# Graph attention layer: normalise, project, score, softmax over neighbours, residual

A Trainium2 kernel in raw Bass, and a series of changes to it. Each change is traced through the code, then its result is given.

The first phase takes batches of 16 row tiles: VectorE computes the row statistics, ScalarE applies normalisation and ReLU, TensorE transposes and projects, and each row's projection and attention score go to a DRAM table. TensorE also packs eight blocks of each adjacency row into bit-weighted sums, from which VectorE extracts up to 16 neighbour columns per row with `max`, `max_index` and bit operations. The second phase walks the row tiles with `steps`: TensorE lays the edges out in 640 slots, GpSimd gathers their table rows, and the softmax and weighted sum run over the slots before the residual is added. Tiles that hold more edges than this path can carry are recomputed densely at the end. Semaphores whose values count tiles order the engines, and explicit `v.drain()` calls order VectorE with itself.

## The inputs

The reference program's inputs, by name, type and shape:

~~~text
x: float32 [8192, 256]
adj: int32 [8192, 8192]
L0_gnn_W: float32 [256, 256]
L0_gnn_b: float32 [256]
L0_gnn_a: float32 [256, 1]
~~~

## The kernel

This version passes the check below.

~~~python
import concourse.bass as bass
from concourse import mybir
from contextlib import ExitStack
def gnn_layer(nc: bass.Bass, x: bass.AP, adj: bass.AP, W: bass.AP, b: bass.AP, a: bass.AP, out: bass.AP):
    f32, bf16, i32, u32 = mybir.dt.float32, mybir.dt.bfloat16, mybir.dt.int32, mybir.dt.uint32
    ALU, ACT, AX = mybir.AluOpType, mybir.ActivationFunctionType, mybir.AxisListType
    P = 128
    N, D = x.shape
    T = N // P
    DK = D // P
    HALF = N // 2
    NBLK = 8
    BW = N // NBLK
    BANK = 512
    NB = BW // BANK
    NCH = 4
    CW = BW // NCH
    NF = NCH * 8
    K = 16
    NG = 5
    CAP = NG * P
    LW = K + 2
    TW = D + 2
    ONE, E = D, D + 1
    NEG = -1e30
    EPS = 1e-5
    BATCH = 16
    NBATCH = T // BATCH
    QUAD = 4
    LAG = 2 * NBATCH
    GB = 8
    EXPMASK, MANT, EBIAS = 0x7F800000, 23, 127
    table = nc.dram_tensor("table", (N, TW), f32, kind="Internal").ap()
    erow = nc.dram_tensor("erow", (T, P), f32, kind="Internal").ap()
    x_b = x.rearrange("(n i p) d -> n p i d", p=P, i=BATCH)
    x_t = x.rearrange("(t p) d -> t p d", p=P)
    out_t = out.rearrange("(t p) d -> t p d", p=P)
    adj_t = adj.rearrange("(t p) (h c) -> t h p c", p=P, h=2)
    table_q = table.rearrange("(q i p) c -> q p i c", p=P, i=QUAD)
    table_g = table.rearrange("(g i p) c -> g p i c", p=P, i=GB)
    with ExitStack() as ctx:
        def sb(name, shape, dt):
            return ctx.enter_context(nc.sbuf_tensor(name, shape, dt))
        def ps(name, shape, dt=f32):
            return ctx.enter_context(nc.psum_tensor(name, shape, dt))
        def sem(name):
            return ctx.enter_context(nc.semaphore(name))
        ident = sb("ident", [P, P], f32)
        shifts = sb("shifts", [P, NBLK, P], bf16)
        ones = sb("ones", [P, P], f32)
        base = sb("base", [P, NCH, 8], f32)
        w_sb = sb("w_sb", [P, DK, D], f32)
        bias = sb("bias", [P, D], f32)
        avec = sb("avec", [P, D], f32)
        adj_sb = sb("adj_sb", [P, 2, 2, HALF], i32)
        mask = sb("mask", [P, 2, 2, HALF], bf16)
        halfdeg = sb("halfdeg", [P, 2, T], f32)
        deg = sb("deg", [P, T], f32)
        found = sb("found", [P, T], f32)
        vals = sb("vals", [P, 2, NF], f32)
        pos = sb("pos", [P, NF], u32)
        expo = sb("expo", [P, 2, NF], i32)
        col = sb("col", [P, NF], f32)
        key = sb("key", [P, 2, NF], f32)
        key2 = sb("key2", [P, 2 * NF], f32)
        top = sb("top", [P, K], f32)
        junk16 = sb("junk16", [P, K], f32)
        lists = sb("lists", [P, T, LW], f32)
        upto = sb("upto", [P, P], f32)
        place = sb("place", [P, CAP], f32)
        nth = sb("nth", [P, NG, K], f32)
        number = sb("number", [P, P], f32)
        ends = sb("ends", [P, 1], f32)
        begun = sb("begun", [P, CAP], f32)
        band = sb("band", [P, 2, CAP], f32)
        which = sb("which", [P, 2, NG, K], f32)
        edge = sb("edge", [P, NG, K], f32)
        ekey = sb("ekey", [P, NG], f32)
        idx = sb("idx", [P, 2, NG], u32)
        owner = sb("owner", [P, 2, NG], f32)
        slots = sb("slots", [P, 2, NG, TW], f32)
        back = sb("back", [P, 2, NG, P], f32)
        pen = sb("pen", [P, K], f32)
        which_e = sb("which_e", [P, 2, NG, K], f32)
        sc = sb("sc", [P, K], f32)
        rmax = sb("rmax", [P, 1], f32)
        nmax = sb("nmax", [P, 1], f32)
        arg = sb("arg", [P, NG], f32)
        wt = sb("wt", [P, 2, NG], f32)
        wback = sb("wback", [P, 2, NG, P], f32)
        dmax = sb("dmax", [P, 1], f32)
        rden = sb("rden", [P, 1], f32)
        xt = sb("xt", [P, 2, D], f32)
        ot = sb("ot", [P, 2, D], f32)
        xb = sb("xb", [P, 2, BATCH * D], f32)
        xrows = xb[:, :, :].rearrange("p b (i d) -> p b i d", d=D)
        stats = sb("stats", [P, BATCH, 6], f32)
        msum = sb("msum", [P, BATCH], f32)
        mdif = sb("mdif", [P, BATCH], f32)
        var = sb("var", [P, BATCH], f32)
        std = sb("std", [P, BATCH], f32)
        rstd = sb("rstd", [P, BATCH], f32)
        nmr = sb("nmr", [P, BATCH], f32)
        h = sb("h", [P, 2, D], f32)
        hT = sb("hT", [P, 2, D], f32)
        zb = sb("zb", [P, 2, D], f32)
        th = sb("th", [P, 2, D], f32)
        junk = sb("junk", [P, D], f32)
        stage = sb("stage", [P, 2, QUAD, TW], f32)
        hsum = sb("hsum", [P, 2, QUAD], f32)
        escore = sb("escore", [P, 2, QUAD], f32)
        epen = sb("epen", [P, 2, QUAD], f32)
        escores = sb("escores", [P, T], f32)
        lost = sb("lost", [P, 2, T], f32)
        tover = sb("tover", [1, T], f32)
        den = sb("den", [P, 1], f32)
        tord = sb("tord", [1, T], f32)
        tflag = sb("tflag", [1, T], f32)
        tkey = sb("tkey", [1, T], f32)
        tlist = sb("tlist", [1, T], f32)
        tiles = sb("tiles", [1, T], i32)
        nflag = sb("nflag", [1, 1], f32)
        ntiles = sb("ntiles", [1, 1], i32)
        eT = sb("eT", [T, P], f32)
        packed = [[ps(f"packed{p}{n}", [P, BANK]) for n in range(NB)] for p in range(2)]
        pT = [ps(f"pT{p}", [P, BANK]) for p in range(2)]
        pz = [ps(f"pz{p}", [P, BANK]) for p in range(2)]
        acc = pT
        found_at = pz[0][:, 0:NG * LW].rearrange("p (g w) -> p g w", w=LW)
        es = pz[1][:, 0:K]
        end = pz[0][:, NG * LW:NG * LW + 1]
        nmax_at = pz[1][:, 2 * K:2 * K + NG]
        consts = sem("consts")
        gconst = sem("gconst")
        params_in = sem("params_in")
        x_in = [sem(f"x_in{p}") for p in range(2)]
        var_ready = sem("var_ready")
        std_ready = sem("std_ready")
        rstd_ready = sem("rstd_ready")
        h_ready = [sem(f"h_ready{p}") for p in range(2)]
        hT_psum = [sem(f"hT_psum{p}") for p in range(2)]
        hT_ready = [sem(f"hT_ready{p}") for p in range(2)]
        z_psum = [sem(f"z_psum{p}") for p in range(2)]
        z_staged = [sem(f"z_staged{p}") for p in range(2)]
        zb_ready = [sem(f"zb_ready{p}") for p in range(2)]
        th_ready = [sem(f"th_ready{p}") for p in range(2)]
        dotted = [sem(f"dotted{p}") for p in range(2)]
        staged = sem("staged")
        stored = sem("stored")
        stage_free = [sem(f"stage_free{p}") for p in range(2)]
        adj_in = [[sem(f"adj_in{p}{i}") for i in range(2)] for p in range(2)]
        adj_free = [[sem(f"adj_free{p}{i}") for i in range(2)] for p in range(2)]
        mask_free = [[sem(f"mask_free{p}{i}") for i in range(2)] for p in range(2)]
        packed_free = [sem(f"packed_free{p}") for p in range(2)]
        idx_ready = sem("idx_ready")
        gathering = sem("gathering")
        gathered = [sem(f"gathered{p}") for p in range(2)]
        back_ready = sem("back_ready")
        which_e_ready = sem("which_e_ready")
        es_ready = sem("es_ready")
        nmax_ready = sem("nmax_ready")
        nmax_at_ready = sem("nmax_at_ready")
        arg_ready = sem("arg_ready")
        wt_ready = sem("wt_ready")
        wback_ready = sem("wback_ready")
        acc_ready = sem("acc_ready")
        band_ready = sem("band_ready")
        found_at_ready = sem("found_at_ready")
        end_ready = sem("end_ready")
        end_used = sem("end_used")
        xt_in = [sem(f"xt_in{p}") for p in range(2)]
        ot_ready = sem("ot_ready")
        ot_out = [sem(f"ot_out{p}") for p in range(2)]
        lost_ready = sem("lost_ready")
        lost_psum = sem("lost_psum")
        list_ready = sem("list_ready")
        et_psum = sem("et_psum")
        et_ready = sem("et_ready")
        erow_out = sem("erow_out")
        g_adj = sem("g_adj")
        g_e = sem("g_e")
        g_x = sem("g_x")
        g_table = [sem(f"g_table{p}") for p in range(2)]
        g_nmax = sem("g_nmax")
        g_w = sem("g_w")
        g_tr = [sem(f"g_tr{p}") for p in range(2)]
        g_wT = [sem(f"g_wT{p}") for p in range(2)]
        g_mm = [sem(f"g_mm{p}") for p in range(2)]
        g_acc = sem("g_acc")
        g_ot = sem("g_ot")
        g_out = sem("g_out")
        g_stored = sem("g_stored")
        g_mask_i = adj_sb[:, 0, :, :].rearrange("p h c -> p (h c)")
        g_mask_f = g_mask_i.bitcast(f32)
        g_w_f = adj_sb[:, 1, :, :].rearrange("p h c -> p (h c)").bitcast(f32)
        g_tab = [xb[:, p, 0:GB * TW].rearrange("p (i c) -> p i c", c=TW) for p in range(2)]
        g_wTs = [wback[:, p, 0:4, :].rearrange("p k c -> p (k c)") for p in range(2)]
        NL = T // GB
        NQ = T // 4
        NCONST = 10 + NBLK
        block = ctx.enter_context(nc.Block())
        def steps(engine, step, scans):
            full = scans // 2
            for k in range(2):
                for par in range(2):
                    step(k, par, first=(k + par == 0))
            with engine.Fori(2, full) as k:
                step(k, 0)
                step(k, 1)
            if scans % 2:
                step(full, 0)
                step(full, 1, scanning=False)
                full += 1
            with engine.Fori(full, T // 2 - 2) as k:
                step(k, 0, scanning=False)
                step(k, 1, scanning=False)
            step(T // 2 - 2, 0, scanning=False)
            step(T // 2 - 2, 1, scanning=False, ahead=2)
            step(T // 2 - 1, 0, scanning=False, ahead=1)
            step(T // 2 - 1, 1, scanning=False, ahead=0)
        def free(m):
            return m + 1
        def ready(m):
            return m + 2
        def free2(n):
            return n + 1
        def ready2(n):
            return n + 3
        def after(k, par):
            return (k, 1) if par == 0 else (k + 1, 0)
        def before(k, par):
            return (k, 0) if par == 1 else (k - 1, 1)
        @block.sync
        def _(sp):
            sp.dma_start(w_sb[:, :, :], W.rearrange("(k p) d -> p k d", p=P)).then_inc(params_in, 16)
            sp.dma_start(bias[:, :], b.partition_broadcast(P)).then_inc(params_in, 16)
            sp.dma_start(avec[:, :], a.rearrange("d o -> (o d)").partition_broadcast(P)).then_inc(params_in, 16)
            with sp.Fori(0, T // 2) as k:
                for par in range(2):
                    for i in range(2):
                        sp.wait_ge(adj_free[par][i], free(k))
                        sp.dma_start(adj_sb[:, par, i, :],
                                     adj_t[bass.ds(2 * k + par, 1), i, :, :].rearrange("o p c -> (o p) c"))\
                          .then_inc(adj_in[par][i], 16)
            sp.wait_ge(list_ready, 1)
            count = sp.value_load(ntiles[0:1, 0:1], min_val=0, max_val=T)
            with sp.If(count > 0):
                for par in range(2):
                    sp.wait_ge(ot_out[par], 16 * (T // 2))
                sp.wait_ge(et_ready, 1)
                sp.dma_start(erow[:, :], eT[:, :]).then_inc(erow_out, 16)
                sp.wait_ge(erow_out, 16)
                sp.sem_inc(g_stored, 1)
                with sp.Fori(0, count) as r:
                    tile = sp.value_load(tiles[0:1, bass.ds(r, 1)], min_val=0, max_val=T - 1)
                    sp.wait_ge(g_stored, free(r))
                    sp.dma_start(g_mask_i, adj[bass.ds(tile * P, P), :]).then_inc(g_adj, 16)
                    sp.dma_start(g_w_f, erow.rearrange("t p -> (t p)").partition_broadcast(P)).then_inc(g_e, 16)
                    sp.dma_start(xt[:, 0, :], x[bass.ds(tile * P, P), :]).then_inc(g_x, 16)
                    for g in range(NL):
                        if g >= 2:
                            sp.wait_ge(g_mm[1], NQ // 2 * r + g - 1)
                        sp.dma_start(g_tab[g % 2], table_g[g]).then_inc(g_table[g % 2], 16)
                    sp.wait_ge(g_ot, r + 1)
                    sp.dma_start(out[bass.ds(tile * P, P), :], ot[:, 0, :]).then_inc(g_out, 16)
                    sp.wait_ge(g_out, 16 * (r + 1))
                    sp.sem_inc(g_stored, 1)
        @block.gpsimd
        def _(pool):
            for q in range(2):
                pool.sem_inc(stage_free[q], 1)
            nc.gpsimd.memset(ident[:, :], 0.0).then_inc(gconst, 1)
            nc.gpsimd.memset(shifts[:, :, :], 0.0).then_inc(gconst, 1)
            for par in range(2):
                pool.dma_start(xrows[:, par, :, :], x_b[par]).then_inc(x_in[par], 16)
            nc.gpsimd.memset(ones[:, :], 1.0).then_inc(gconst, 1)
            nc.gpsimd.memset(stage[:, :, :, ONE], 1.0).then_inc(consts, 1)
            nc.gpsimd.memset(slots[:, :, :, :], 0.0).then_inc(consts, 1)
            nc.gpsimd.iota(lists[:, :, K + 1], pattern=[[0, T]], base=1, channel_multiplier=1,
                           allow_small_or_imprecise_dtypes=True).then_inc(consts, 1)
            nc.gpsimd.iota(place[:, :], pattern=[[1, CAP]], base=0, channel_multiplier=0,
                           allow_small_or_imprecise_dtypes=True).then_inc(consts, 1)
            nc.gpsimd.iota(nth[:, :, :], pattern=[[P, NG], [-1, K]], base=0, channel_multiplier=1,
                           allow_small_or_imprecise_dtypes=True).then_inc(consts, 1)
            nc.gpsimd.iota(number[:, :], pattern=[[1, P]], base=1, channel_multiplier=0,
                           allow_small_or_imprecise_dtypes=True).then_inc(consts, 1)
            nc.gpsimd.iota(base[:, :, :], pattern=[[-CW, NCH], [0, 8]], base=N + EBIAS * BW,
                           channel_multiplier=0, allow_small_or_imprecise_dtypes=True).then_inc(consts, 1)
            nc.gpsimd.iota(tord[:, :], pattern=[[-1, T]], base=T, channel_multiplier=0,
                           allow_small_or_imprecise_dtypes=True).then_inc(consts, 1)
            pool.wait_ge(gconst, 3)
            nc.gpsimd.affine_select(out=ident[:, :], in_=ident[:, :], compare_op=ALU.not_equal, fill=1.0,
                                    base=0, pattern=[[-1, P]], channel_multiplier=1).then_inc(consts, 1)
            nc.gpsimd.affine_select(out=upto[:, :], in_=ones[:, :], compare_op=ALU.is_ge, fill=0.0,
                                    base=0, pattern=[[1, P]], channel_multiplier=-1).then_inc(consts, 1)
            for j in range(NBLK):
                nc.gpsimd.affine_select(out=shifts[:, j, :], in_=shifts[:, j, :], compare_op=ALU.not_equal,
                                        fill=float(2 ** j), base=0, pattern=[[-1, P]],
                                        channel_multiplier=1).then_inc(consts, 1)
            for n in range(NBATCH):
                for q in range(BATCH // QUAD):
                    g = n * (BATCH // QUAD) + q
                    pool.wait_ge(staged, g + 1)
                    pool.dma_start(table_q[g], stage[:, g % 2, :, :]).then_inc(stored, 16)
                    pool.wait_ge(stored, 16 * (g + 1))
                    pool.sem_inc(stage_free[g % 2], 1)
                if n + 2 < NBATCH:
                    for u in range(2):
                        pool.wait_ge(h_ready[u], ready(BATCH // 2 * (n + 1) - 1))
                    pool.dma_start(xrows[:, n % 2, :, :], x_b[n + 2]).then_inc(x_in[n % 2], 16)
            last_row = pool.alloc_register("last_row")
            pool.reg_mov(last_row, N - 1)
            def gather(k, par):
                n = 2 * k + par
                pool.wait_ge(idx_ready, n + 1)
                pool.wait_ge(acc_ready, free2(n))
                pool.sem_inc(gathering, 1)
                for g in range(NG):
                    pool.indirect_dma_start(
                        out=slots[:, par, g, :], out_offset=None, in_=table[:, :],
                        in_offset=bass.IndirectOffsetOnAxis(ap=idx[:, par, g:g + 1], axis=0),
                        bounds_check=last_row, oob_is_err=False).then_inc(gathered[par], 16)
                for g in range(NG):
                    last = nc.gpsimd.tensor_scalar(back[:, par, g, :], number[:, :], owner[:, par, g:g + 1], None,
                                                   op0=ALU.is_equal)
                last.then_inc(back_ready, 1)
            with pool.Fori(0, T // 2) as k:
                gather(k, 0)
                gather(k, 1)
        @block.scalar
        def _(act):
            for par in range(2):
                for i in range(2):
                    act.sem_inc(adj_free[par][i], 1)
            def scan(k, par, halves=(0, 1)):
                for i in halves:
                    act.wait_ge(adj_in[par][i], 16 * (k + 1))
                    act.wait_ge(mask_free[par][i], free(k))
                    nc.scalar.activation(mask[:, par, i, :], adj_sb[:, par, i, :], ACT.Relu,
                                         accum_out=halfdeg[:, i, bass.ds(2 * k + par, 1)])\
                      .then_inc(adj_free[par][i], 1)
            def relu(d, bp, hf, j):
                m, u = 4 * (4 * d + 2 * bp + hf) + j // 2, j % 2
                act.wait_ge(hT_psum[u], free(m))
                i = 8 * hf + j
                nc.scalar.activation(h[:, u, :], xrows[:, bp, bass.ds(i, 1), :].rearrange("p o d -> p (o d)"),
                                     ACT.Relu, scale=rstd[:, bass.ds(i, 1)],
                                     bias=nmr[:, bass.ds(i, 1)]).then_inc(h_ready[u], 1)
            def stage_z(d, bp, hf, j):
                m, u, q = 4 * (4 * d + 2 * bp + hf) + j // 2, j % 2, j // 4
                act.wait_ge(z_psum[u], ready(m))
                if j % 4 == 0:
                    act.wait_ge(stage_free[q], free(4 * d + 2 * bp + hf))
                nc.scalar.copy(stage[:, q, j % 4, 0:D], pz[u][:, 0:D]).then_inc(z_staged[u], 1)
            def tanh(d, bp, hf, j):
                m, u, q = 4 * (4 * d + 2 * bp + hf) + j // 2, j % 2, j // 4
                act.wait_ge(zb_ready[u], ready(m))
                act.wait_ge(dotted[u], free(m))
                nc.scalar.activation(th[:, u, :], zb[:, u, :], ACT.Tanh,
                                     accum_out=hsum[:, q, j % 4:j % 4 + 1]).then_inc(th_ready[u], 1)
            for u in range(2):
                act.sem_inc(h_ready[u], 1)
                act.sem_inc(z_staged[u], 1)
                act.sem_inc(th_ready[u], 1)
            with act.Fori(0, NBATCH // 2) as d:
                for bp in range(2):
                    act.wait_ge(var_ready, 2 * d + bp + 1)
                    nc.scalar.activation(std[:, :], var[:, :], ACT.Sqrt).then_inc(std_ready, 1)
                    act.wait_ge(rstd_ready, 2 * d + bp + 1)
                    with act.Fori(0, 2) as hf:
                        relu(d, bp, hf, 0)
                        relu(d, bp, hf, 1)
                        for j in range(8):
                            stage_z(d, bp, hf, j)
                            if j + 2 < 8:
                                relu(d, bp, hf, j + 2)
                            tanh(d, bp, hf, j)
                    scan(2 * d + bp, 0)
                    scan(2 * d + bp, 1)
            def load_x(k, par):
                act.wait_ge(ot_ready, free2(2 * k + par))
                act.dma_start(xt[:, par, :], x_t[bass.ds(2 * k + par, 1), :, :].rearrange("o p d -> (o p) d"))\
                   .then_inc(xt_in[par], 16)
            def store(k, par):
                act.wait_ge(ot_ready, ready2(2 * k + par))
                act.dma_start(out_t[bass.ds(2 * k + par, 1), :, :].rearrange("o p d -> (o p) d"), ot[:, par, :])\
                   .then_inc(ot_out[par], 16)
            def step(k, par, first=False, scanning=True, ahead=3):
                if scanning:
                    scan(k + LAG // 2 + 1, par, [0])
                act.wait_ge(arg_ready, 2 * k + par + 1)
                nc.scalar.activation(wt[:, par, :], arg[:, :], ACT.Exp).then_inc(wt_ready, 1)
                if scanning:
                    scan(k + LAG // 2 + 1, par, [1])
                if not first:
                    store(*before(k, par))
                load_x(k, par)
            scan(LAG // 2, 0)
            scan(LAG // 2, 1)
            steps(act, step, T - LAG - 2)
            store(T // 2 - 1, 1)
            for par in range(2):
                act.wait_ge(ot_out[par], 16 * (T // 2))
            act.wait_ge(list_ready, 1)
            count = act.value_load(ntiles[0:1, 0:1], min_val=0, max_val=T)
            with act.If(count > 0):
                with act.Fori(0, count) as r:
                    act.wait_ge(g_nmax, r + 1)
                    nc.scalar.activation(g_w_f, g_w_f, ACT.Exp, bias=nmax[:, :],
                                         accum_out=den[:, :]).then_inc(g_w, 1)
        @block.tensor
        def _(pe):
            for par in range(2):
                pe.sem_inc(hT_psum[par], 1)
                pe.sem_inc(z_psum[par], 1)
                pe.sem_inc(acc_ready, 1)
                for i in range(2):
                    pe.sem_inc(mask_free[par][i], 1)
            pe.wait_ge(consts, NCONST)
            pe.wait_ge(params_in, 48)
            def pack(k, par, halves=(0, 1)):
                for i in halves:
                    pe.wait_ge(adj_free[par][i], ready(k))
                    if i == 0:
                        pe.wait_ge(packed_free[par], free(k))
                    for j in range(NBLK // 2):
                        for n in range(NB):
                            last = nc.tensor.matmul(packed[par][n][:, :], shifts[:, i * NBLK // 2 + j, :],
                                                    mask[:, par, i, j * BW + n * BANK:j * BW + (n + 1) * BANK],
                                                    start=(i == 0 and j == 0), stop=(i == 1 and j == NBLK // 2 - 1))
                    last.then_inc(mask_free[par][i], 1)
            def turn(d, bp, hf, j):
                m, u = 4 * (4 * d + 2 * bp + hf) + j // 2, j % 2
                pe.wait_ge(h_ready[u], ready(m))
                pe.wait_ge(hT_ready[u], free(m))
                for c in range(DK):
                    last = nc.tensor.transpose(pT[u][:, c * P:(c + 1) * P], h[:, u, c * P:(c + 1) * P], ident[:, :])
                last.then_inc(hT_psum[u], 1)
            def project(d, bp, hf, j):
                m, u = 4 * (4 * d + 2 * bp + hf) + j // 2, j % 2
                pe.wait_ge(hT_ready[u], ready(m))
                pe.wait_ge(z_staged[u], free(m))
                for c in range(DK):
                    last = nc.tensor.matmul(pz[u][:, 0:D], hT[:, u, c * P:(c + 1) * P], w_sb[:, c, :],
                                            start=(c == 0), stop=(c == DK - 1))
                last.then_inc(z_psum[u], 1)
            with pe.Fori(0, NBATCH // 2) as d:
                for bp in range(2):
                    with pe.Fori(0, 2) as hf:
                        turn(d, bp, hf, 0)
                        for j in range(8):
                            if j + 1 < 8:
                                turn(d, bp, hf, j + 1)
                            project(d, bp, hf, j)
                    pack(2 * d + bp, 0)
                    pack(2 * d + bp, 1)
            for u in range(2):
                pe.wait_ge(z_staged[u], ready(T // 2 - 1))
            def prefix(n):
                nc.tensor.matmul(end, upto[:, :], found[:, bass.ds(n, 1)], start=True, stop=True).then_inc(end_ready, 1)
            def look_up(k, par, ahead=True):
                n = 2 * k + par
                pe.wait_ge(band_ready, n + 1)
                if ahead:
                    prefix(n + 1)
                for g in range(NG):
                    last = nc.tensor.matmul(found_at[:, g, :], band[:, par, g * P:(g + 1) * P],
                                            lists[:, bass.ds(n, 1), :].rearrange("p o w -> p (o w)"),
                                            start=True, stop=True)
                last.then_inc(found_at_ready, 1)
            def scores_back(k, par):
                n = 2 * k + par
                pe.wait_ge(back_ready, n + 1)
                pe.wait_ge(which_e_ready, n + 1)
                for g in range(NG):
                    last = nc.tensor.matmul(es, back[:, par, g, :], which_e[:, par, g, :],
                                            start=(g == 0), stop=(g == NG - 1))
                last.then_inc(es_ready, 1)
            def max_out(k, par):
                pe.wait_ge(nmax_ready, 2 * k + par + 1)
                for g in range(NG):
                    last = nc.tensor.matmul(nmax_at[:, g:g + 1], band[:, par, g * P:(g + 1) * P], nmax[:, :],
                                            start=True, stop=True)
                last.then_inc(nmax_at_ready, 1)
            def sum_edges(k, par):
                n = 2 * k + par
                pe.wait_ge(wback_ready, n + 1)
                pe.wait_ge(ot_ready, free2(n))
                for g in range(NG):
                    last = nc.tensor.matmul(acc[par][:, 0:D + 1], wback[:, par, g, :], slots[:, par, g, 0:D + 1],
                                            start=(g == 0), stop=(g == NG - 1))
                last.then_inc(acc_ready, 1)
            def step(k, par, first=False, scanning=True, ahead=3):
                scores_back(k, par)
                max_out(k, par)
                if scanning:
                    pack(*after(k + LAG // 2, par))
                sum_edges(k, par)
                if ahead >= 2:
                    look_up(k + 1, par, ahead=(ahead == 3))
            pack(LAG // 2, 0)
            prefix(0)
            for par in range(2):
                look_up(0, par)
            steps(pe, step, T - LAG - 1)
            pe.wait_ge(lost_ready, 1)
            nc.tensor.matmul(pT[0][:, 0:2 * T], ones[:, :], lost[:, :, :].rearrange("p a t -> p (a t)"),
                             start=True, stop=True).then_inc(lost_psum, 1)
            pe.wait_ge(list_ready, 1)
            count = pe.value_load(ntiles[0:1, 0:1], min_val=0, max_val=T)
            with pe.If(count > 0):
                nc.tensor.transpose(pz[0][0:T, 0:P], escores[:, :], ident[:, :]).then_inc(et_psum, 1)
                with pe.Fori(0, count) as r:
                    def products(q):
                        pe.wait_ge(g_wT[q % 2], NQ // 2 * r + q // 2 + 1)
                        g = q // 2
                        pe.wait_ge(g_table[g % 2], 16 * (NL // 2 * r + g // 2 + 1))
                        for c in range(4):
                            last = nc.tensor.matmul(acc[0][:, 0:D], g_wTs[q % 2][:, c * P:(c + 1) * P],
                                                    g_tab[g % 2][:, 4 * (q % 2) + c, 0:D],
                                                    start=(q == 0 and c == 0), stop=(q == NQ - 1 and c == 3))
                        last.then_inc(g_mm[q % 2], 1)
                        return last
                    pe.wait_ge(g_w, r + 1)
                    for q in range(NQ):
                        if q >= 2:
                            pe.wait_ge(g_wT[q % 2], NQ // 2 * r + q // 2)
                        for c in range(4):
                            last = nc.tensor.transpose(packed[q % 2][0][:, c * P:(c + 1) * P],
                                                       g_w_f[:, (4 * q + c) * P:(4 * q + c + 1) * P], ident[:, :])
                        last.then_inc(g_tr[q % 2], 1)
                        if q >= 1:
                            products(q - 1)
                    products(NQ - 1)
        @block.vector
        def _(dve):
            for par in range(2):
                dve.sem_inc(packed_free[par], 1)
                dve.sem_inc(hT_ready[par], 1)
                dve.sem_inc(zb_ready[par], 1)
                dve.sem_inc(dotted[par], 1)
                dve.sem_inc(ot_ready, 1)
            dve.wait_ge(consts, NCONST)
            dve.wait_ge(params_in, 48)
            v = nc.vector
            def find(k, par):
                dve.wait_ge(mask_free[par][1], ready(k))
                v.tensor_tensor(deg[:, bass.ds(2 * k + par, 1)], halfdeg[:, 0, bass.ds(2 * k + par, 1)],
                                halfdeg[:, 1, bass.ds(2 * k + par, 1)], op=ALU.add)
                chunks = [packed[par][c * CW // BANK][:, c * CW % BANK:c * CW % BANK + CW] for c in range(NCH)]
                for c in range(NCH):
                    v.max(out=vals[:, 0, 8 * c:8 * c + 8], in_=chunks[c])
                v.drain()
                for c in range(NCH):
                    last = v.max_index(out=pos[:, 8 * c:8 * c + 8], in_max=vals[:, 0, 8 * c:8 * c + 8],
                                       in_values=chunks[c])
                last.then_inc(packed_free[par], 1)
            def collect(k, par):
                v.drain()
                v.tensor_single_scalar(expo[:, 0, :], vals[:, 0, :].bitcast(i32), EXPMASK, op=ALU.bitwise_and)
                v.drain()
                v.tensor_tensor(vals[:, 1, :], vals[:, 0, :], expo[:, 0, :].bitcast(f32), op=ALU.subtract)
                v.tensor_tensor(col[:, :], base[:, :, :].rearrange("p c e -> p (c e)"), pos[:, :], op=ALU.subtract)
                v.drain()
                v.tensor_single_scalar(expo[:, :, :], vals[:, :, :].bitcast(i32), MANT, op=ALU.logical_shift_right)
                v.drain()
                for o in range(2):
                    v.scalar_tensor_tensor(key[:, o, :], in0=expo[:, o, :], scalar=-float(BW), in1=col[:, :],
                                           op0=ALU.mult, op1=ALU.add)
                v.drain()
                v.scalar_tensor_tensor(key2[:, :], in0=vals[:, :, :].rearrange("p o f -> p (o f)"), scalar=0.0,
                                       in1=key[:, :, :].rearrange("p o f -> p (o f)"), op0=ALU.is_gt, op1=ALU.mult)
                v.drain()
                v.max(out=top[:, 0:8], in_=key2[:, :])
                v.drain()
                v.match_replace(out=key2[:, :], in_to_replace=top[:, 0:8], in_values=key2[:, :], imm_value=0.0)
                v.drain()
                v.max(out=top[:, 8:16], in_=key2[:, :])
                v.drain()
                v.tensor_scalar(junk16[:, :], top[:, :], 0.0, None, op0=ALU.is_gt, op1=ALU.add,
                                accum_out=found[:, bass.ds(2 * k + par, 1)])
                v.tensor_scalar(lists[:, bass.ds(2 * k + par, 1), 0:K].rearrange("p o s -> p (o s)"), top[:, :],
                                1.0, None, op0=ALU.mult)
                v.drain()
            def copy_hT(d, bp, hf, j):
                m, u = 4 * (4 * d + 2 * bp + hf) + j // 2, j % 2
                dve.wait_ge(hT_psum[u], ready(m))
                dve.wait_ge(z_psum[u], free(m))
                nc.vector.tensor_copy(hT[:, u, :], pT[u][:, 0:D]).then_inc(hT_ready[u], 1)
            def add_bias(d, bp, hf, j):
                m, u, q = 4 * (4 * d + 2 * bp + hf) + j // 2, j % 2, j // 4
                dve.wait_ge(z_staged[u], ready(m))
                dve.wait_ge(th_ready[u], free(m))
                nc.vector.tensor_tensor(zb[:, u, :], stage[:, q, j % 4, 0:D], bias[:, :],
                                        op=ALU.add).then_inc(zb_ready[u], 1)
            def dot_a(d, bp, hf, j):
                m, u, q = 4 * (4 * d + 2 * bp + hf) + j // 2, j % 2, j // 4
                dve.wait_ge(th_ready[u], ready(m))
                nc.vector.scalar_tensor_tensor(junk[:, :], in0=th[:, u, :], scalar=1.0, in1=avec[:, :],
                                               op0=ALU.mult, op1=ALU.mult,
                                               accum_out=escore[:, q, j % 4:j % 4 + 1]).then_inc(dotted[u], 1)
            def scores(d, bp, hf, q):
                nc.vector.drain()
                nc.vector.tensor_scalar(epen[:, q, :], hsum[:, q, :], 0.0, NEG, op0=ALU.is_equal, op1=ALU.mult)
                nc.vector.drain()
                g = 2 * (4 * d + 2 * bp + hf) + q
                nc.vector.tensor_tensor(escores[:, bass.ds(QUAD * g, QUAD)], escore[:, q, :], epen[:, q, :], op=ALU.add)
                nc.vector.tensor_tensor(stage[:, q, :, E], escore[:, q, :], epen[:, q, :],
                                        op=ALU.add).then_inc(staged, 1)
            with dve.Fori(0, NBATCH // 2) as d:
                for bp in range(2):
                    v = nc.vector
                    with dve.Fori(0, BATCH) as i:
                        dve.wait_ge(x_in[bp], 16 * (d + 1))
                        v.bn_stats(out=stats[:, bass.ds(i, 1), :].rearrange("p o s -> p (o s)"),
                                   in_=xrows[:, bp, bass.ds(i, 1), :].rearrange("p o d -> p (o d)"))
                    v.drain()
                    v.tensor_tensor(msum[:, :], stats[:, :, 1], stats[:, :, 4], op=ALU.add)
                    v.tensor_tensor(mdif[:, :], stats[:, :, 1], stats[:, :, 4], op=ALU.subtract)
                    v.tensor_tensor(var[:, :], stats[:, :, 2], stats[:, :, 5], op=ALU.add)
                    v.drain()
                    v.scalar_tensor_tensor(mdif[:, :], in0=mdif[:, :], scalar=0.25, in1=mdif[:, :],
                                           op0=ALU.mult, op1=ALU.mult)
                    v.tensor_scalar(var[:, :], var[:, :], 1.0 / D, EPS, op0=ALU.mult, op1=ALU.add)
                    v.drain()
                    v.tensor_tensor(var[:, :], var[:, :], mdif[:, :], op=ALU.add).then_inc(var_ready, 1)
                    dve.wait_ge(std_ready, 2 * d + bp + 1)
                    v.reciprocal(rstd[:, :], std[:, :])
                    v.drain()
                    v.scalar_tensor_tensor(nmr[:, :], in0=msum[:, :], scalar=-0.5, in1=rstd[:, :],
                                           op0=ALU.mult, op1=ALU.mult).then_inc(rstd_ready, 1)
                    with dve.Fori(0, 2) as hf:
                        copy_hT(d, bp, hf, 0)
                        copy_hT(d, bp, hf, 1)
                        for j in range(8):
                            add_bias(d, bp, hf, j)
                            if j + 2 < 8:
                                copy_hT(d, bp, hf, j + 2)
                            dot_a(d, bp, hf, j)
                            if j % 4 == 3:
                                scores(d, bp, hf, j // 4)
                    for par in range(2):
                        find(2 * d + bp, par)
                        collect(2 * d + bp, par)
            v = nc.vector
            def select(k, par):
                dve.wait_ge(found_at_ready, 2 * k + par + 1)
                v.tensor_tensor(which[:, par, :, :], nth[:, :, :],
                                found_at[:, :, K:K + 1].broadcast_to([P, NG, K]), op=ALU.is_equal)
                v.tensor_copy(owner[:, par, :], found_at[:, :, K + 1])
                v.drain()
                v.tensor_tensor(edge[:, :, :], which[:, par, :, :], found_at[:, :, 0:K], op=ALU.mult)
                v.drain()
                v.tensor_reduce(ekey[:, :], edge[:, :, :], axis=AX.X, op=ALU.add)
                v.drain()
                v.tensor_scalar(idx[:, par, :], ekey[:, :], -1.0, float(N), op0=ALU.mult, op1=ALU.add)\
                 .then_inc(idx_ready, 1)
            def score_edges(k, par):
                n = 2 * k + par
                dve.wait_ge(gathered[par], 16 * NG * (k + 1))
                v.tensor_tensor(which_e[:, par, :, :], which[:, par, :, :],
                                slots[:, par, :, E:E + 1].broadcast_to([P, NG, K]), op=ALU.mult)\
                 .then_inc(which_e_ready, 1)
                v.tensor_scalar(pen[:, :], lists[:, bass.ds(n, 1), 0:K].rearrange("p o s -> p (o s)"),
                                0.0, NEG, op0=ALU.is_equal, op1=ALU.mult)
                v.drain()
            def bounds(k, par):
                n = 2 * k + par
                dve.wait_ge(end_ready, n + 1)
                v.tensor_tensor(lists[:, bass.ds(n, 1), K], end, found[:, bass.ds(n, 1)], op=ALU.subtract)
                v.tensor_copy(ends[:, :], end)
            def row_max(k, par):
                dve.wait_ge(es_ready, 2 * k + par + 1)
                v.tensor_tensor(sc[:, :], es, pen[:, :], op=ALU.add)
                v.drain()
                v.tensor_reduce(rmax[:, :], sc[:, :], axis=AX.X, op=ALU.max)
                v.drain()
                v.tensor_scalar(nmax[:, :], rmax[:, :], -1.0, -NEG / 10, op0=ALU.mult, op1=ALU.min)\
                 .then_inc(nmax_ready, 1)
            def less_max(k, par):
                dve.wait_ge(nmax_at_ready, 2 * k + par + 1)
                v.tensor_tensor(arg[:, :], slots[:, par, :, E], nmax_at, op=ALU.add)
                v.drain()
                v.tensor_scalar(arg[:, :], arg[:, :], 1.0, None, op0=ALU.min).then_inc(arg_ready, 1)
            def begin(k, par):
                n = 2 * k + par
                v.drain()
                v.tensor_scalar(begun[:, :], place[:, :], lists[:, bass.ds(n, 1), K], None, op0=ALU.is_ge)
                v.drain()
            def lay_out(k, par):
                v.scalar_tensor_tensor(band[:, par, :], in0=place[:, :], scalar=ends[:, :], in1=begun[:, :],
                                       op0=ALU.is_lt, op1=ALU.mult).then_inc(band_ready, 1)
            def weigh(k, par):
                dve.wait_ge(wt_ready, 2 * k + par + 1)
                v.tensor_tensor(wback[:, par, :, :], back[:, par, :, :],
                                wt[:, par, :].unsqueeze(2).broadcast_to([P, NG, P]), op=ALU.mult)\
                 .then_inc(wback_ready, 1)
            def finish(k, par):
                n = 2 * k + par
                dve.wait_ge(acc_ready, ready2(n))
                v.tensor_scalar(dmax[:, :], acc[par][:, D:D + 1], 1e-30, None, op0=ALU.max)
                v.drain()
                v.reciprocal(rden[:, :], dmax[:, :])
                v.drain()
                dve.wait_ge(xt_in[par], 16 * (k + 1))
                if not (isinstance(k, int) and k == 0):
                    dve.wait_ge(ot_out[par], 16 * k)
                v.scalar_tensor_tensor(ot[:, par, :], in0=acc[par][:, 0:D], scalar=rden[:, :],
                                       in1=xt[:, par, :], op0=ALU.mult, op1=ALU.add).then_inc(ot_ready, 1)
            def step(k, par, first=False, scanning=True, ahead=3):
                if ahead >= 1:
                    select(*after(k, par))
                score_edges(k, par)
                if not first:
                    finish(*before(k, par))
                row_max(k, par)
                if ahead >= 2:
                    bounds(k + 1, par)
                    begin(k + 1, par)
                less_max(k, par)
                if ahead >= 2:
                    lay_out(k + 1, par)
                if scanning:
                    find(k + LAG // 2, par)
                weigh(k, par)
                if scanning:
                    collect(k + LAG // 2, par)
            for par in range(2):
                bounds(0, par)
                begin(0, par)
                lay_out(0, par)
                if par == 0:
                    select(0, 0)
            steps(dve, step, T - LAG)
            finish(T // 2 - 1, 1)
            v.drain()
            v.tensor_copy(lost[:, 1, :], found[:, :])
            v.tensor_tensor(lost[:, 0, :], deg[:, :], found[:, :], op=ALU.subtract).then_inc(lost_ready, 1)
            dve.wait_ge(lost_psum, 1)
            v.tensor_scalar(tover[:, :], pT[0][0:1, T:2 * T], float(CAP), None, op0=ALU.is_gt)
            v.drain()
            v.scalar_tensor_tensor(tflag[:, :], in0=pT[0][0:1, 0:T], scalar=0.0, in1=tover[:, :],
                                   op0=ALU.is_gt, op1=ALU.max)
            v.drain()
            v.tensor_reduce(nflag[:, :], tflag[:, :], axis=AX.X, op=ALU.add)
            v.drain()
            v.tensor_tensor(tkey[:, :], tflag[:, :], tord[:, :], op=ALU.mult)
            v.tensor_copy(ntiles[:, :], nflag[:, :])
            v.drain()
            for g in range(T // 8):
                v.max(out=tlist[:, 8 * g:8 * g + 8], in_=tkey[:, :])
                v.drain()
                v.match_replace(out=tkey[:, :], in_to_replace=tlist[:, 8 * g:8 * g + 8], in_values=tkey[:, :],
                                imm_value=0.0)
                v.drain()
            v.tensor_scalar(tiles[:, :], tlist[:, :], -1.0, float(T), op0=ALU.mult, op1=ALU.add)
            v.drain().then_inc(list_ready, 1)
            dve.wait_ge(list_ready, 1)
            count = dve.value_load(ntiles[0:1, 0:1], min_val=0, max_val=T)
            with dve.If(count > 0):
                dve.wait_ge(et_psum, 1)
                v.tensor_copy(eT[:, :], pz[0][0:T, 0:P]).then_inc(et_ready, 1)
                with dve.Fori(0, count) as r:
                    dve.wait_ge(g_adj, 16 * (r + 1))
                    v.tensor_scalar(g_mask_f, g_mask_i, 0.0, NEG, op0=ALU.is_le, op1=ALU.mult)
                    v.drain()
                    dve.wait_ge(g_e, 16 * (r + 1))
                    v.tensor_tensor(g_w_f, g_w_f, g_mask_f, op=ALU.add)
                    v.drain()
                    v.tensor_reduce(rmax[:, :], g_w_f, axis=AX.X, op=ALU.max)
                    v.drain()
                    v.tensor_scalar(nmax[:, :], rmax[:, :], -1.0, -NEG / 10, op0=ALU.mult, op1=ALU.min)\
                     .then_inc(g_nmax, 1)
                    dve.wait_ge(g_w, r + 1)
                    v.tensor_scalar(dmax[:, :], den[:, :], 1e-30, None, op0=ALU.max)
                    v.drain()
                    v.reciprocal(rden[:, :], dmax[:, :])
                    for q in range(NQ):
                        dve.wait_ge(g_tr[q % 2], NQ // 2 * r + q // 2 + 1)
                        if q >= 2:
                            dve.wait_ge(g_mm[q % 2], NQ // 2 * r + q // 2)
                        v.tensor_copy(g_wTs[q % 2], packed[q % 2][0][:, :]).then_inc(g_wT[q % 2], 1)
                    dve.wait_ge(g_mm[1], NQ // 2 * (r + 1))
                    dve.wait_ge(g_x, 16 * (r + 1))
                    v.scalar_tensor_tensor(ot[:, 0, :], in0=acc[0][:, 0:D], scalar=rden[:, :], in1=xt[:, 0, :],
                                           op0=ALU.mult, op1=ALU.add).then_inc(g_ot, 1)
_INS = ['x', 'adj', 'L0_gnn_W', 'L0_gnn_b', 'L0_gnn_a']
def kernel(**inputs):
    import numpy as _np
    import concourse.bacc as _bacc
    from concourse import mybir as _mybir
    from concourse.bass_utils import run_bass_kernel_spmd as _run
    nc = _bacc.Bacc("TRN2", target_bir_lowering=False, num_devices=1)
    arrays, args = {}, []
    for name in _INS:
        v = _np.ascontiguousarray(inputs[name])
        arrays[f"in_{name}_dram"] = v
        args.append(nc.dram_tensor(f"in_{name}_dram", v.shape, _mybir.dt.from_np(v.dtype), kind="ExternalInput").ap())
    out = nc.dram_tensor("out_dram", args[0].shape, _mybir.dt.float32, kind="ExternalOutput").ap()
    gnn_layer(nc, *args, out)
    return _run(nc, [arrays], core_ids=[0]).results[0]["out_dram"]
~~~

## The check

Each version is built for the chip and then run in the instruction-level simulator with its race detector on. The run must end, and the outputs must be finite and agree with the reference within bounds. A version can fail by a data race (a PSUM bank conflict among them), a semaphore race, a deadlock, NaN or inf, wrong values, a read of memory that it has not written, or a refusal by the build. The simulator fills memory that was never written with NaN and refuses most reads of bytes that still belong to an earlier tile.

## Change 1, to the kernel above

~~~diff
--- before.py
+++ after.py
@@ -128,7 +128,7 @@
         acc = pT
         found_at = pz[0][:, 0:NG * LW].rearrange("p (g w) -> p g w", w=LW)
         es = pz[1][:, 0:K]
-        end = pz[0][:, NG * LW:NG * LW + 1]
+        end = pz[1][:, K:K + 1]
         nmax_at = pz[1][:, 2 * K:2 * K + NG]
         consts = sem("consts")
         gconst = sem("gconst")
~~~

The change moves `end`, the one-column output of `prefix`, from the `pz[0]` bank of `found_at` to column `K` of `pz[1]`, beside `es` and `nmax_at`. Two things are to be checked: whether the `prefix` matmul in `look_up` starts only after the reads of `es` and `nmax_at` end, and whether the reads of `end` in `bounds` are ordered against `max_out`, released by `nmax_ready`.

In the tensor step, `look_up(k + 1, par, ahead=(ahead == 3))` opens with `pe.wait_ge(band_ready, n + 1)`, and `prefix(n + 1)` follows it. `lay_out` raises `band_ready` after `row_max` and `less_max`. A `v.drain()` follows the read of `es` in the first and the read of `nmax_at` in the second, so `prefix` starts after both have ended.

In the vector step, `row_max` ends with `.then_inc(nmax_ready, 1)` and `bounds(k + 1, par)` comes next. Take `step(0, 0)`: `bounds(1, 0)` needs `end_ready` at 3. `prefix(0)`, `prefix(1)` and `prefix(2)` precede `scores_back(0, 0)` on TensorE, so that count is already there and VectorE goes straight on to read `end`, column 16 of `pz[1]`, twice.

`max_out(0, 0)` waits only for `nmax_ready` at 1, which says nothing of those two later reads, and writes columns 32 to 36 of the same bank. The Trainium skill's page "PSUM — Partial Sum Buffer" states that two engines on one bank and quadrant collide even at disjoint columns. The `tensor_copy` from `end` races the matmul.

Verdict: it fails with a data race.

Result: the version failed with a data race.

~~~text
PsumBankConflict: PSUM bank conflict (core 0): PE WRITE(pz1) and the earlier DVE READ(pz1) both use PSUM bank 7, partitions 0-31, and nothing orders them: the earlier instruction is DVE instruction #529 and engine PE is only synchronized with DVE instructions through #527. Two engines may not access one 2048-byte PSUM bank within the same 32-partition quadrant at the same time, reads included and whether or not their bytes overlap (here partitions 0-127 on DVE and 0-127 on PE): the bank is one single-ported RAM per partition and the hardware does not arbitrate. On trn2 the NEFF runs to completion and NRT reports TRAINIUM_NC_ERROR_TYPE_PSUM_COLLISION (NRT_EXEC_COMPLETED_WITH_ERR, code 1004), a colliding read can return corrupted data and a colliding Activation or DVE write is mostly dropped; measured for every pairing of a PE write, an Activation read or write and a DVE read or write in one block, clean across quadrants and across banks. Order the two with a semaphore wait, or put them on different banks. (neuron-cc's scheduler fences such pairs, in a pass concourse does not run; Tile serializes the accesses to each PSUM bank.)
[cut]
~~~

## Change 2, to the kernel above

~~~diff
--- before.py
+++ after.py
@@ -663,7 +663,6 @@
                  .then_inc(which_e_ready, 1)
                 v.tensor_scalar(pen[:, :], lists[:, bass.ds(n, 1), 0:K].rearrange("p o s -> p (o s)"),
                                 0.0, NEG, op0=ALU.is_equal, op1=ALU.mult)
-                v.drain()
             def bounds(k, par):
                 n = 2 * k + par
                 dve.wait_ge(end_ready, n + 1)
~~~

The change removes the `v.drain()` that ends `score_edges`, directly after the write of `pen`. Two things are to be checked: whether in the step with `first=True`, which skips `finish`, the write of `pen` is complete before `row_max` reads it behind `es_ready`, and whether in every other step the drains inside `finish` order that write before that read.

`steps` passes `first=(k + par == 0)`, so `step(0, 0)` skips `finish(*before(k, par))`. Its vector order is then the write of `which_e` with `.then_inc(which_e_ready, 1)`, the write of `pen`, `dve.wait_ge(es_ready, 1)`, and the `tensor_tensor` of `row_max`, which reads `es` and `pen`. `es_ready` comes from `scores_back`, which waits for `back_ready` at 1, raised by GpSimd, and `which_e_ready` at 1. That last increment belongs to the instruction before the write of `pen`, and the write of `pen` raises no semaphore. The wait therefore proves `which_e` complete and proves nothing of `pen`. The Trainium skill's page "VectorE: DVE Perf Modes" says that a read after a write on this engine is not safe by program order alone.

Every other step calls `finish`, whose two `v.drain()` calls stand around `v.reciprocal(rden[:, :], dmax[:, :])`, after the write of `pen` and before `row_max`. They order the pair in those steps. In `step(0, 0)` the read of `pen` races its write.

Verdict: it fails with a data race.

Result: the version failed with a data race.

~~~text
RaceCondition: Single-core race (core 0)
READ(pen) without proper synchronization with prior op WRITE(pen) which is DVE instruction #524, but this READ is only synchronized with DVE instructions through #523.
Prior Instruction I-2824 : DVE TensorScalarPtr out=[dt.float32@pen_set:[[16, 128], [1, 16]]] in=[dt.float32@lists_set:[[1152, 128], [1, 16]], 0, -1000000000000000000000000000000] op0=AluOpType.is_equal reverse0=False op1=AluOpType.mult reverse1=False apply_transpose=False is_tensor_scalar_addr=False is_scalar_tensor_tensor=False is_tensor_tensor_scan=False negate_second_output=False 
Current Instruction I-2826 : DVE TensorTensor wait:S[es_ready]>=1 out=[dt.float32@sc_set:[[16, 128], [1, 16]]] in=[dt.float32@pz1_set:[[512, 128], [1, 16]], dt.float32@pen_set:[[16, 128], [1, 16]]] op=AluOpType.add 
~~~

## Change 3, to the kernel above

~~~diff
--- before.py
+++ after.py
@@ -128,7 +128,7 @@
         acc = pT
         found_at = pz[0][:, 0:NG * LW].rearrange("p (g w) -> p g w", w=LW)
         es = pz[1][:, 0:K]
-        end = pz[0][:, NG * LW:NG * LW + 1]
+        end = pz[1][:, K:K + 1]
         nmax_at = pz[1][:, 2 * K:2 * K + NG]
         consts = sem("consts")
         gconst = sem("gconst")
@@ -385,7 +385,7 @@
                 act.wait_ge(ot_ready, ready2(2 * k + par))
                 act.dma_start(out_t[bass.ds(2 * k + par, 1), :, :].rearrange("o p d -> (o p) d"), ot[:, par, :])\
                    .then_inc(ot_out[par], 16)
-            def step(k, par, first=False, scanning=True, ahead=3):
+            def step(k, par, first=False, scanning=True, ahead=2):
                 if scanning:
                     scan(k + LAG // 2 + 1, par, [0])
                 act.wait_ge(arg_ready, 2 * k + par + 1)
@@ -456,13 +456,12 @@
                     pack(2 * d + bp, 1)
             for u in range(2):
                 pe.wait_ge(z_staged[u], ready(T // 2 - 1))
-            def prefix(n):
+            def prefix(k, par):
+                n = 2 * k + par
                 nc.tensor.matmul(end, upto[:, :], found[:, bass.ds(n, 1)], start=True, stop=True).then_inc(end_ready, 1)
-            def look_up(k, par, ahead=True):
+            def look_up(k, par):
                 n = 2 * k + par
                 pe.wait_ge(band_ready, n + 1)
-                if ahead:
-                    prefix(n + 1)
                 for g in range(NG):
                     last = nc.tensor.matmul(found_at[:, g, :], band[:, par, g * P:(g + 1) * P],
                                             lists[:, bass.ds(n, 1), :].rearrange("p o w -> p (o w)"),
@@ -490,17 +489,21 @@
                     last = nc.tensor.matmul(acc[par][:, 0:D + 1], wback[:, par, g, :], slots[:, par, g, 0:D + 1],
                                             start=(g == 0), stop=(g == NG - 1))
                 last.then_inc(acc_ready, 1)
-            def step(k, par, first=False, scanning=True, ahead=3):
+            def step(k, par, first=False, scanning=True, ahead=2):
                 scores_back(k, par)
+                if ahead == 2:
+                    prefix(k + 1, par)
+                if scanning:
+                    pack(*after(k + LAG // 2, par), [0])
                 max_out(k, par)
                 if scanning:
-                    pack(*after(k + LAG // 2, par))
+                    pack(*after(k + LAG // 2, par), [1])
                 sum_edges(k, par)
-                if ahead >= 2:
-                    look_up(k + 1, par, ahead=(ahead == 3))
+                if ahead == 2:
+                    look_up(k + 1, par)
             pack(LAG // 2, 0)
-            prefix(0)
             for par in range(2):
+                prefix(0, par)
                 look_up(0, par)
             steps(pe, step, T - LAG - 1)
             pe.wait_ge(lost_ready, 1)
@@ -543,7 +546,7 @@
             dve.wait_ge(consts, NCONST)
             dve.wait_ge(params_in, 48)
             v = nc.vector
-            def find(k, par):
+            def scan(k, par):
                 dve.wait_ge(mask_free[par][1], ready(k))
                 v.tensor_tensor(deg[:, bass.ds(2 * k + par, 1)], halfdeg[:, 0, bass.ds(2 * k + par, 1)],
                                 halfdeg[:, 1, bass.ds(2 * k + par, 1)], op=ALU.add)
@@ -555,8 +558,6 @@
                     last = v.max_index(out=pos[:, 8 * c:8 * c + 8], in_max=vals[:, 0, 8 * c:8 * c + 8],
                                        in_values=chunks[c])
                 last.then_inc(packed_free[par], 1)
-            def collect(k, par):
-                v.drain()
                 v.tensor_single_scalar(expo[:, 0, :], vals[:, 0, :].bitcast(i32), EXPMASK, op=ALU.bitwise_and)
                 v.drain()
                 v.tensor_tensor(vals[:, 1, :], vals[:, 0, :], expo[:, 0, :].bitcast(f32), op=ALU.subtract)
@@ -639,9 +640,8 @@
                             dot_a(d, bp, hf, j)
                             if j % 4 == 3:
                                 scores(d, bp, hf, j // 4)
-                    for par in range(2):
-                        find(2 * d + bp, par)
-                        collect(2 * d + bp, par)
+                    scan(2 * d + bp, 0)
+                    scan(2 * d + bp, 1)
             v = nc.vector
             def select(k, par):
                 dve.wait_ge(found_at_ready, 2 * k + par + 1)
@@ -682,12 +682,11 @@
                 v.tensor_tensor(arg[:, :], slots[:, par, :, E], nmax_at, op=ALU.add)
                 v.drain()
                 v.tensor_scalar(arg[:, :], arg[:, :], 1.0, None, op0=ALU.min).then_inc(arg_ready, 1)
-            def begin(k, par):
+            def lay_out(k, par):
                 n = 2 * k + par
                 v.drain()
                 v.tensor_scalar(begun[:, :], place[:, :], lists[:, bass.ds(n, 1), K], None, op0=ALU.is_ge)
                 v.drain()
-            def lay_out(k, par):
                 v.scalar_tensor_tensor(band[:, par, :], in0=place[:, :], scalar=ends[:, :], in1=begun[:, :],
                                        op0=ALU.is_lt, op1=ALU.mult).then_inc(band_ready, 1)
             def weigh(k, par):
@@ -707,27 +706,23 @@
                     dve.wait_ge(ot_out[par], 16 * k)
                 v.scalar_tensor_tensor(ot[:, par, :], in0=acc[par][:, 0:D], scalar=rden[:, :],
                                        in1=xt[:, par, :], op0=ALU.mult, op1=ALU.add).then_inc(ot_ready, 1)
-            def step(k, par, first=False, scanning=True, ahead=3):
+            def step(k, par, first=False, scanning=True, ahead=2):
                 if ahead >= 1:
                     select(*after(k, par))
                 score_edges(k, par)
+                if scanning:
+                    scan(k + LAG // 2, par)
+                if ahead == 2:
+                    bounds(k + 1, par)
+                row_max(k, par)
                 if not first:
                     finish(*before(k, par))
-                row_max(k, par)
-                if ahead >= 2:
-                    bounds(k + 1, par)
-                    begin(k + 1, par)
                 less_max(k, par)
-                if ahead >= 2:
+                if ahead == 2:
                     lay_out(k + 1, par)
-                if scanning:
-                    find(k + LAG // 2, par)
                 weigh(k, par)
-                if scanning:
-                    collect(k + LAG // 2, par)
             for par in range(2):
                 bounds(0, par)
-                begin(0, par)
                 lay_out(0, par)
                 if par == 0:
                     select(0, 0)
~~~

The change moves `end` into `pz[1]`, issues `prefix` after `scores_back`, splits `pack` around `max_out`, fuses `find` with `collect` and `begin` with `lay_out`, and reorders the vector step. Two things are to be checked: whether `prefix`, `bounds`, `row_max` and `max_out` never access bank `pz[1]` from two engines at once, and whether `scan` orders `vals` and `pos` before their readers without the dropped drain.

With n = 2k + par, a tensor step writes `pz[1]` in the order `es`, `end`, `nmax_at`. Matmuls complete in program order, and two `prefix` calls precede the steps, so the value n + 3 of `end_ready` that `bounds(k + 1, par)` awaits means that `es` and `end` are both written. VectorE then reads `end` and `es`, drains twice in `row_max`, and only then raises `nmax_ready` to n + 1, which releases `max_out`. `less_max` reads `nmax_at` behind `nmax_at_ready` and drains. The next `scores_back` needs `which_e_ready` at n + 2, raised one vector step later. Before the steps, `prefix(0, 1)` follows the wait on `band_ready` in `look_up(0, 0)`, behind `bounds(0, 0)`. The two engines alternate on the bank.

In `scan`, four `v.max` calls write `vals`, a `v.drain()` follows, and `max_index` writes `pos`. The `EXPMASK` instruction reads `vals` behind that drain. `pos` is first read for `col`, behind the drain after `EXPMASK`. In the reordered step, `score_edges` still drains after `pen` and `lay_out` opens with a drain after `bounds`. Every reader is ordered.

Verdict: it passes the check.

Result: the version passed the check.

## Change 4, on top of change 3

~~~diff
--- before.py
+++ after.py
@@ -211,11 +211,9 @@
                 step(full, 0)
                 step(full, 1, scanning=False)
                 full += 1
-            with engine.Fori(full, T // 2 - 2) as k:
+            with engine.Fori(full, T // 2 - 1) as k:
                 step(k, 0, scanning=False)
                 step(k, 1, scanning=False)
-            step(T // 2 - 2, 0, scanning=False)
-            step(T // 2 - 2, 1, scanning=False, ahead=2)
             step(T // 2 - 1, 0, scanning=False, ahead=1)
             step(T // 2 - 1, 1, scanning=False, ahead=0)
         def free(m):
~~~

The change extends the last `Fori` of `steps` to `T // 2 - 1` and deletes the two unrolled steps at `T // 2 - 2`. Two things are to be checked: whether the default `ahead` in each engine's `step` gives the looped pair the same `prefix`, `bounds` and `look_up` calls as before, and whether each engine's `full` makes the loops cover every pair exactly once.

In the version it starts from, all three `step` functions declare `ahead=2`. The deleted calls passed `scanning=False`, one with the default and one with `ahead=2`; the loop body passes `scanning=False` and keeps the default. Pair `T // 2 - 2` thus still issues `prefix(k + 1, par)`, `bounds(k + 1, par)` and `look_up(k + 1, par)`. At T = 64 there are 2 + 62 `prefix` increments against 64 waits in `bounds`, the last for 64. Only the type of `k` changes, and `isinstance(k, int) and k == 0` in `finish` was already false for the integers 29 and 30.

For T = 64, `LAG` is 8. ScalarE passes 54 scans, so `full` is 27. TensorE passes 55: `full` is 27, the odd branch does pair 27, and `full` becomes 28. VectorE passes 56, giving 28. `Fori` excludes its end, so pairs 0 and 1 are unrolled, the two loops meet at `full` (with pair 27 between them on TensorE), the second loop ends with pair 30, and the closing calls do pair 31. All 32 pairs run once on each engine.

Verdict: it passes the check.

Result: the version passed the check.

## Change 5, on top of change 4

~~~diff
--- before.py
+++ after.py
@@ -661,7 +661,6 @@
                  .then_inc(which_e_ready, 1)
                 v.tensor_scalar(pen[:, :], lists[:, bass.ds(n, 1), 0:K].rearrange("p o s -> p (o s)"),
                                 0.0, NEG, op0=ALU.is_equal, op1=ALU.mult)
-                v.drain()
             def bounds(k, par):
                 n = 2 * k + par
                 dve.wait_ge(end_ready, n + 1)
~~~

The change removes the `v.drain()` that ends `score_edges`, after the write of `pen`, in the version where `finish` follows `row_max`. Two things are to be checked: whether in scanning steps the drains inside `scan` complete the write of `pen` before `row_max` reads it, and whether in steps with `scanning=False` something orders that write before the read behind `es_ready`.

In a scanning step, `score_edges` writes `pen` and `scan` follows. After its four `v.max` calls stands a `v.drain()`, and more drains come before `row_max`. The engine is idle there, so the write of `pen` is complete before it is read.

At T = 64 the vector engine's `full` is 28, so `step(28, 0, scanning=False)` is the first without `scan`. It writes `which_e` with its increment, then `pen`, then runs the two instructions of `bounds`, which holds no drain, and enters `row_max`. The waits in between are `end_ready` at 59 and `es_ready` at 57. TensorE raises both behind the waits of `scores_back`, which include `which_e_ready` at 57, an increment of the instruction before the write of `pen`. Neither wait covers `pen`.

The Trainium skill's page "VectorE: DVE Perf Modes" found one intervening instruction enough in its measured cases, so in this loop it is the race detector's rule that breaks; at k = 31 there is no `bounds`, and the read directly follows the write. The first read of `pen` in the non-scanning loop is the data race.

Verdict: it fails with a data race.

Result: the version failed with a data race.

~~~text
RaceCondition: Single-core race (core 0)
READ(pen) without proper synchronization with prior op WRITE(pen) which is DVE instruction #2817, but this READ is only synchronized with DVE instructions through #2816.
Prior Instruction I-3304 : DVE TensorScalarPtr out=[dt.float32@pen_set:[[16, 128], [1, 16]]] in=[dt.float32@lists_set:R[DVE_tmp_3309][[1152, 128], [1, 16]], 0, -1000000000000000000000000000000] op0=AluOpType.is_equal reverse0=False op1=AluOpType.mult reverse1=False apply_transpose=False is_tensor_scalar_addr=False is_scalar_tensor_tensor=False is_tensor_tensor_scan=False negate_second_output=False 
Current Instruction I-3333 : DVE TensorTensor wait:S[es_ready]>=R[DVE_tmp_3330] out=[dt.float32@sc_set:[[16, 128], [1, 16]]] in=[dt.float32@pz1_set:[[512, 128], [1, 16]], dt.float32@pen_set:[[16, 128], [1, 16]]] op=AluOpType.add 
~~~
